# A change to a kernel

A Trainium2 kernel in Tile. Each change is traced through the code before it is run; then its result is given, and at the end why.

## The inputs

From the reference program:

~~~python
kernel_name = 'mk_adaln_d1_jaxref_r4_ba4b26'
_drawn_inputs = setup_inputs
def setup_inputs(seed: int=0):
    np.random.seed(seed)
    _w = jnp.asarray
    def _L0_attn_setup():
        import jax, jax.numpy as jnp
        import numpy as np
        NUM_HEADS = 16
        key = jax.random.key(seed)
        k1, k2, k3, k4 = jax.random.split(key, 4)
        B, N, D = (4, 512, 256)
        inputs = jax.random.normal(k1, (B, N, D), dtype=jnp.float32)
        w_in = jax.random.normal(k2, (3 * D, D), dtype=jnp.float32) * D ** (-0.5)
        w_out = jax.random.normal(k3, (D, D), dtype=jnp.float32) * D ** (-0.5)
        b_out = jax.random.normal(k4, (D,), dtype=jnp.float32) * 0.02
        return {'inputs': inputs, 'w_in': w_in, 'w_out': w_out, 'b_out': b_out}
    _L0_attn_in = _L0_attn_setup()
    def _L0_ffn_setup():
        import jax, jax.numpy as jnp
        import numpy as np
        DIM = 256
        def _reference_tuple_inner(x, W_r, W_k, W_v, mu_r, mu_k):
            B, T, C = x.shape
            x_prev = jnp.concatenate([jnp.zeros((B, 1, C), x.dtype), x[:, :-1, :]], axis=1)
            xr = mu_r * x + (1.0 - mu_r) * x_prev
            xk = mu_k * x + (1.0 - mu_k) * x_prev
            r = jax.nn.sigmoid(jnp.einsum('btc,dc->btd', xr, W_r))
            k = jnp.einsum('btc,dc->btd', xk, W_k)
            k_act = jnp.square(jax.nn.relu(k))
            out = r * jnp.einsum('btc,dc->btd', k_act, W_v)
            new_state = x[:, -1, :]
            return (out, new_state)
        key = jax.random.key(seed)
        ks = jax.random.split(key, 6)
        B, T, C = (8, 512, DIM)
        x = jax.random.normal(ks[0], (B, T, C), dtype=jnp.float32)
        s = 1.0 / np.sqrt(C)
        W_r = jax.random.uniform(ks[1], (C, C), jnp.float32, -s, s)
        W_k = jax.random.uniform(ks[2], (C, C), jnp.float32, -s, s)
        W_v = jax.random.uniform(ks[3], (C, C), jnp.float32, -s, s)
        mu_r = jax.random.uniform(ks[4], (C,), jnp.float32)
        mu_k = jax.random.uniform(ks[5], (C,), jnp.float32)
        return {'x': x, 'W_r': W_r, 'W_k': W_k, 'W_v': W_v, 'mu_r': mu_r, 'mu_k': mu_k}
    _L0_ffn_in = _L0_ffn_setup()
    _L0_c = _w((lambda *s: np.random.randn(*s).astype(np.float32) * 0.05)(8, 256))
    _L0_wmod = _w((lambda *s: np.random.randn(*s).astype(np.float32) * 0.05)(256, 6 * 256) * 256 ** (-0.5))
    _d = {'L0_attn_inputs': _L0_attn_in['inputs'], 'L0_attn_w_in': _L0_attn_in['w_in'], 'L0_attn_w_out': _L0_attn_in['w_out'], 'L0_attn_b_out': _L0_attn_in['b_out'], 'L0_ffn_W_r': _L0_ffn_in['W_r'], 'L0_ffn_W_k': _L0_ffn_in['W_k'], 'L0_ffn_W_v': _L0_ffn_in['W_v'], 'L0_ffn_mu_r': _L0_ffn_in['mu_r'], 'L0_ffn_mu_k': _L0_ffn_in['mu_k'], 'L0_c': _L0_c, 'L0_wmod': _L0_wmod}
    _x0 = _d['L0_attn_inputs']
    _d['L0_attn_inputs'] = jax.random.normal(jax.random.fold_in(jax.random.key(seed), 1), (8, 1024, 256), dtype=_x0.dtype)
    del _x0
    return _d
def setup_inputs(seed=0):
    import zlib
    import numpy as np
    out = dict(_drawn_inputs(seed))
    spreads = {}
    factors = {'L0_attn_b_out': 25.454,
     'L0_ffn_W_r': 8.0,
     'L0_ffn_W_k': 3.02,
     'L0_ffn_W_v': 2.769,
     'L0_ffn_mu_r': 8.0,
     'L0_ffn_mu_k': 5.006}
    for name, (base, spread) in spreads.items():
        noise = np.random.default_rng([zlib.crc32(name.encode()), seed]).standard_normal(out[name].shape)
        drawn = base * np.exp(spread * noise) if base else spread * noise
        out[name] = jnp.asarray(drawn.astype(out[name].dtype))
    for name, factor in factors.items():
        out[name] = (out[name] * factor).astype(out[name].dtype)
    return out
~~~

## The kernel

This version passes the check below. Parts that the changes do not touch are left out, as marked.

~~~python
from contextlib import ExitStack
import concourse.bass as bass
import concourse.tile as tile
from concourse import mybir
from concourse.masks import make_identity
from concourse._compat import with_exitstack
F32 = mybir.dt.float32
AF = mybir.ActivationFunctionType
ALU = mybir.AluOpType
AX = mybir.AxisListType
PSUM = bass.MemoryType.PSUM
P = 128
B, N, D = 8, 1024, 256
H, HD = 16, 16
DC = D // P
CW = 512
NC = N // CW
NT = CW // P
HG = 4
NG = H // HG
ST = 32
SP = 8
EPS = 1e-5
SCALE = HD**-0.5
MASKED = -1e30
VW = H * (HD + 1) + ST - HD - 1
KEPT = 4
DIAGONAL = [(0,), (1,), (2, 3)]
STEPS = (
    [(0, i, True) for i in DIAGONAL]
    + [(1, (i,), False) for i in range(NT)]
    + [(1, i, True) for i in DIAGONAL]
)
FIRST, WHOLE, LAST = range(3), range(3, 7), range(7, 10)
LAG = len(STEPS)
GROUP_ENDS = {2: (0, 1, 2), 4: (3, 4), 6: (5, 6), 9: (7, 8, 9)}
@with_exitstack
def adaln_block(
    ctx: ExitStack,
    tc: tile.TileContext,
    x: bass.AP,
    wqk: bass.AP,
    wv: bass.AP,
    wo: bass.AP,
# ... lines 45 to 53 left out
):
    nc = tc.nc
    const = ctx.enter_context(tc.tile_pool(name="const", bufs=1))
    sb = ctx.enter_context(tc.tile_pool(name="sb", bufs=1))
    dram = ctx.enter_context(tc.tile_pool(name="dram", bufs=1, space=bass.MemoryType.DRAM))
    ps_t = ctx.enter_context(tc.tile_pool(name="ps_t", bufs=4, space=PSUM))
    ps_s = ctx.enter_context(tc.tile_pool(name="ps_s", bufs=2, space=PSUM))
    def bank(name):
        return ps_t.tile([P, CW], F32, tag="t", name=name)
    issued = {}
    strict = [False]
    class InOrder:
        def __init__(self, engine, always=False):
            self.engine, self.always = engine, always
        def __getattr__(self, name):
            f = getattr(self.engine, name)
            def g(*args, **kwargs):
                made = f(*args, **kwargs)
                if self.always or strict[0]:
                    before = issued.get(id(self))
                    if before:
                        tc.add_manual_dep(
                            made.ins,
                            before.name,
                            mybir.DependencyInfo(
                                mybir.DependencyClass.NoSync, mybir.DependencyReason.DATA
                            ),
                            reason="in order",
                        )
                    issued[id(self)] = made.ins
                return made
            return g
    pe, dve, act = InOrder(nc.tensor, True), InOrder(nc.vector), InOrder(nc.scalar)
    pool, sync = InOrder(nc.gpsimd), InOrder(nc.sync)
    clock = [-1]
    due = []
    def later(f, steps=1, urgent=False):
        if strict[0]:
            due.append((clock[0] + steps, not urgent, f))
        else:
            f()
    def transfers():
        some = sorted((d for d in due if d[0] <= clock[0]), key=lambda d: d[1])
        due[:] = [d for d in due if d[0] > clock[0]]
        for _, _, f in some:
            f()
    A = {(b, c): {} for b in range(B) for c in range(NC)}
    G = [dict() for _ in range(B)]
    U = [dict() for _ in range(B * NG)]
    def tokens(ap, b, c):
        return ap[b, c * CW : (c + 1) * CW, :].rearrange("(t p) d -> p t d", p=P)
    def load_xa(b, c):
        place = dict(tag="xb", bufs=3) if (b, c) == (0, 1) else dict(tag="xa")
        A[b, c]["xa"] = sb.tile([P, NT, D], F32, name=f"xa{b}_{c}", **place)
        sync.dma_start(A[b, c]["xa"], tokens(x, b, c))
    load_xa(0, 0)
    def load(ap, cols, name):
        t = const.tile([P, DC, cols], F32, tag=name, name=name)
        sync.dma_start(t, ap.rearrange("(c p) e -> p c e", p=P))
        return t
    scT = load(cT, B, "scT")
    wm = []
    for n, k in enumerate((0, 1, 3, 4)):
        wm.append(sb.tile([P, DC, D], F32, tag="w", bufs=8, name=f"wm{n}"))
        if n < 2:
            sync.dma_start(
                wm[n], wmod[:, k * D : (k + 1) * D].rearrange("(c p) e -> p c e", p=P)
            )
    padded = []
    for c in range(DC):
        padded.append(
            sb.tile([P, 2 * H, ST], F32, tag="mix", bufs=2, name=f"padded{c}")
        )
        sync.dma_start(
            padded[c], wqk[c * P : (c + 1) * P, :].rearrange("p (h e) -> p h e", e=ST)
        )
    load_xa(0, 1)
    for n, k in ((2, 3), (3, 4)):
        sync.dma_start(
            wm[n], wmod[:, k * D : (k + 1) * D].rearrange("(c p) e -> p c e", p=P)
        )
    wqk_sb = const.tile([P, DC, 2 * D], F32, tag="wqk_sb", name="wqk_sb")
    wv_sb = load(wv, D, "wv_sb")
    wgate = const.tile([P, DC, 2, D], F32, tag="wgate", name="wgate")
    for n, k in enumerate((2, 5)):
        sync.dma_start(
            wgate[:, :, n, :],
            wmod[:, k * D : (k + 1) * D].rearrange("(c p) e -> p c e", p=P),
# ... lines 142 to 146 left out
    mus = const.tile([P, 2, DC], F32, tag="mus", name="mus")
    for n, mu in enumerate((mu_r, mu_k)):
        sync.dma_start(mus[:, n, :], mu.rearrange("(c p) -> p c", p=P))
    b_bc = const.tile([P, D], F32, tag="b_bc", name="b_bc")
    sync.dma_start(b_bc, b_out.partition_broadcast(P))
    ident = const.tile([P, P], F32, tag="ident", name="ident")
    make_identity(nc, ident)
    m_half = const.tile([P, NT], F32, tag="m_half", name="m_half")
    pool.memset(m_half, -0.5)
    q_of, k_of = [], []
    for u in range(KEPT):
        q_of.append(const.tile([P, N], F32, tag=f"q{u}", name=f"q{u}"))
        k_of.append(const.tile([P, N], F32, tag=f"k{u}", name=f"k{u}"))
    zero = const.tile([P, 1], F32, tag="zero", name="zero")
    one = const.tile([P, 1], F32, tag="one", name="one")
    pool.memset(zero, 0.0)
    pool.memset(one, 1.0)
    def clear_strips(u, engine=None):
        if engine is None:
            act.copy(q_of[u], zero.to_broadcast([P, N]))
            act.copy(k_of[u], one.to_broadcast([P, N]))
        else:
            engine.memset(q_of[u], 0.0)
            engine.memset(k_of[u], 1.0)
    v_of = []
    for n in range(2 * NC):
        v_of.append(const.tile([P, NT, VW], F32, tag=f"v{n}", name=f"v{n}"))
    padded_of = [
        [
            [
                dram.tile([NC, 2 * HG, ST, CW], F32, tag=f"pad{m}{n}{half}", name=f"pad{m}{n}{half}")
                for half in range(2)
            ]
# ... lines 180 to 183 left out
    def clear_dram(m, half):
        for n, of in enumerate((q_of[3], k_of[3])):
            for c in range(NC):
                sync.dma_start(padded_of[m][n][half][c, :, HD:, :], of[:, :CW])
    def clear_v(n):
        to = v_of[n].rearrange("p t e -> p (t e)")
        act.copy(to, one.to_broadcast([P, NT * VW]))
    def strips(t):
        return t.rearrange("(j s) n -> j s n", s=ST)
    def row_of(t):
        return strips(t)[:, HD, :]
    def v_tile(b, i):
        return v_of[(b * NC + i // NT) % (2 * NC)][:, i % NT]
    modT = const.tile([P, 4, DC, B], F32, tag="modT", name="modT")
    sg = const.tile([P, DC, B], F32, tag="sg", name="sg")
    act.activation(sg, scT, AF.Tanh, scale=0.5)
    dve.tensor_scalar(sg, sg, 1.0, 0.5, ALU.add, ALU.mult)
    dve.tensor_mul(scT, scT, sg)
    def modulation(n0):
        pm = bank(f"pm{n0}")
        for n in (n0, n0 + 1):
            for f in range(DC):
                at = ((n - n0) * DC + f) * B
                for c in range(DC):
                    pe.matmul(
                        pm[:, at : at + B],
                        wm[n][:, c, f * P : (f + 1) * P],
                        scT[:, c, :],
                        start=(c == 0),
                        stop=(c == DC - 1),
                    )
        dve.tensor_copy(
            modT[:, n0 : n0 + 2].rearrange("p k f b -> p (k f b)"), pm[:, : 2 * DC * B]
        )
        dve.tensor_scalar_add(modT[:, n0 + 1], modT[:, n0 + 1], 1.0)
    SHIFT_A, SCALE_A, SHIFT_B, SCALE_B = range(4)
    gates_of = dram.tile([B, 2 * D], F32, tag="gates", name="gates")
    def gates():
        pg = bank("pg")
        for c in range(DC):
            pe.matmul(
                pg[:B, :],
                scT[:, c, :],
                wgate[:, c].rearrange("p n e -> p (n e)"),
                start=(c == 0),
                stop=(c == DC - 1),
            )
        both = sb.tile([B, 2, 2 * D], F32, tag="h", bufs=2, name="gates")
        sign, gate = both[:, 0, :], both[:, 1, :]
        act.activation(gate, pg[:B, :], AF.Abs)
        dve.tensor_scalar(sign, pg[:B, :], 0.0, 2.0, ALU.is_ge, ALU.mult)
        dve.tensor_scalar_max(gate, gate, 0.25)
        dve.scalar_tensor_tensor(gate, sign, -1.0, gate, ALU.add, ALU.mult)
        dve.tensor_scalar_mul(gate[:, D:], gate[:, D:], 0.5)
        later(lambda: sync.dma_start(gates_of, gate))
    def rows_of_gates(b):
        G[b]["gates"] = sb.tile([P, 2 * D], F32, tag="gates", name=f"gates{b}")
        sync.dma_start(G[b]["gates"], gates_of[b, :].partition_broadcast(P))
    def fold(b, n):
        gate = G[b]["gates"]
        name, of = (("wo", wo_sb), ("wv", wfv_sb))[n]
        G[b][name] = sb.tile([P, DC, D], F32, tag=f"{name}b", bufs=2, name=f"{name}b{b}")
        for c in range(DC):
            pool.tensor_mul(G[b][name][:, c, :], of[:, c, :], gate[:, n * D : (n + 1) * D])
        if n == 0:
            G[b]["bias"] = sb.tile([P, D], F32, tag="biasb", bufs=2, name=f"biasb{b}")
            pool.tensor_mul(G[b]["bias"], b_bc, gate[:, :D])
    def statistics(xt, S, tag, half):
        if half == 0:
            S["st"] = sb.tile([P, NT, 6], F32, tag="st", bufs=2, name=f"st{tag}")
            S["mv"] = sb.tile([P, NT, 2], F32, tag="mv", bufs=2, name=f"mv{tag}")
            S["rs"] = sb.tile([P, NT], F32, tag="rs", bufs=2, name=f"rs{tag}")
            S["away"] = sb.tile([P, NT], F32, tag="away", bufs=2, name=f"away{tag}")
        st, mv, rs = S["st"], S["mv"], S["rs"]
        for t in (2 * half, 2 * half + 1):
            dve.bn_stats(st[:, t, :], xt[:, t, :])
            dve.bn_aggr(mv[:, t, :], st[:, t, :])
        of = slice(2 * half, 2 * half + 2)
        dve.tensor_scalar_add(rs[:, of], mv[:, of, 1], EPS)
        pool.tensor_tensor(rs[:, of], rs[:, of], m_half[:, of], ALU.pow)
        away = S["away"][:, of]
        pool.tensor_mul(away, mv[:, of, 0], rs[:, of])
        pool.tensor_scalar_mul(away, away, -1.0)
    def normalise(xt, S, tag, half):
        if half == 0:
            S["h"] = sb.tile([P, NT, D], F32, tag="h", bufs=2, name=f"h{tag}")
        h, mv, rs = S["h"], S["mv"], S["rs"]
        for t in (2 * half, 2 * half + 1):
            if strict[0]:
                act.activation(
                    h[:, t, :],
                    xt[:, t, :],
                    AF.Identity,
                    bias=S["away"][:, t : t + 1],
                    scale=rs[:, t : t + 1],
                )
            else:
                dve.tensor_scalar(
                    h[:, t, :],
# ... lines 283 to 285 left out
                    ALU.subtract,
                    ALU.mult,
                )
    def transposed(h, to, b, d, shift, scale, name):
        pt = bank(name)
        for t in range(NT):
            pe.transpose(
                pt[:, t * P : (t + 1) * P], h[:, t, d * P : (d + 1) * P], ident
            )
        act.activation(
            to,
            pt,
            AF.Identity,
            bias=modT[:, shift, d, b : b + 1],
            scale=modT[:, scale, d, b : b + 1],
        )
    def rows(to, lhs, rhs, ts):
        for n, t in enumerate(ts):
            for d in range(DC):
                pe.matmul(
                    to[:, n * D : (n + 1) * D],
                    lhs[:, d, t * P : (t + 1) * P],
                    rhs[:, d, :],
                    start=(d == 0),
                    stop=(d == DC - 1),
                )
    def prep(b, c):
        S = A[b, c]
        def stats(half):
            statistics(S["xa"], S, f"a{b}_{c}", half)
        def norm(half):
            normalise(S["xa"], S, f"a{b}_{c}", half)
            if half == 0:
                return
            nxt = b * NC + c + 1
            if 1 < nxt < B * NC:
                later(lambda: load_xa(nxt // NC, nxt % NC))
        def turn():
            S["hT"] = sb.tile([P, DC, CW], F32, tag="hT", bufs=2, name=f"hT{b}_{c}")
            for d in range(DC):
                name = f"pta{b}_{c}_{d}"
                transposed(S["h"], S["hT"][:, d, :], b, d, SHIFT_A, SCALE_A, name)
        def qk(n, half):
            pq = bank(f"pq{b}_{c}_{n}_{half}")
            at = n * D + half * P
            for d in range(DC):
                pe.matmul(
                    pq,
                    wqk_sb[:, d, at : at + P],
                    S["hT"][:, d, :],
                    start=(d == 0),
                    stop=(d == DC - 1),
                )
            w = sb.tile([P, CW], F32, tag="qk", bufs=2, name=f"qk{b}_{c}_{n}_{half}")
            if n == 0:
                act.mul(w, pq, SCALE)
            else:
                act.copy(w, pq)
            def to_strips():
                queue = act if n else sync
                for g2 in range(2):
                    to = (q_of, k_of)[n][(b * NG + 2 * half + g2) % KEPT]
                    for j in range(HG):
                        queue.dma_start(
                            to[j * ST : j * ST + HD, c * CW : (c + 1) * CW],
                            w[(g2 * HG + j) * HD : (g2 * HG + j + 1) * HD, :],
                        )
            if b or half:
                later(lambda: sync.dma_start(padded_of[b % 2][n][half][c, :, :HD, :], w))
            else:
                to_strips()
        def v(t0):
            pv = bank(f"pv{b}_{c}_{t0}")
            rows(pv, S["hT"], wv_sb, (t0, t0 + 1))
            to = v_of[(b * NC + c) % (2 * NC)]
            act.copy(
                to[:, t0 : t0 + 2, : H * (HD + 1)].rearrange(
                    "p t (h e) -> p t h e", e=HD + 1
                )[:, :, :, :HD],
                pv.rearrange("p (t h e) -> p t h e", t=2, e=HD),
            )
        return dict(
            stats0=lambda: stats(0),
            stats1=lambda: stats(1),
            norm0=lambda: norm(0),
            norm1=lambda: norm(1),
            turn=turn,
            q0=lambda: qk(0, 0),
            k0=lambda: qk(1, 0),
            q1=lambda: qk(0, 1),
            k1=lambda: qk(1, 1),
            v0=lambda: v(0),
            v2=lambda: v(2),
        )
    def to_chip(u):
        b, g = divmod(u, NG)
        for n, of in enumerate((q_of, k_of)):
            heads = slice(g % 2 * HG, (g % 2 + 1) * HG)
            sync.dma_start(
                of[u % KEPT].rearrange("p (c n) -> p c n", c=NC),
                padded_of[b % 2][n][g // 2][:, heads].rearrange("c h s n -> (h s) c n"),
            )
    def maxima(u, k, half):
        c, tiles, diagonal = STEPS[k]
        V = U[u]
        q, kk = q_of[u % KEPT], k_of[u % KEPT]
        if ("max", c) not in V:
            V["max", c] = sb.tile(
                [P, c + 1, HG * NT], F32, tag=f"max{c}", bufs=2, name=f"max{u}_{c}"
            )
        mx = V["max", c][:, 0 if diagonal else 1]
        js = (2 * half, 2 * half + 1)
        pp = ps_s.tile([P, 2, CW], F32, tag="s", name=f"pp{u}_{k}_{half}")
        parts, at = [], 0
        for i in tiles:
            t = NT - 1 - i if diagonal else i
            n = (t + 1) * P if diagonal else CW
            parts.append((t, slice(at, at + n)))
            at += n
        def products(m):
            if m >= len(parts):
                return
            t, cols = parts[m]
            q0 = c * CW + t * P
            k0 = c * CW if diagonal else 0
            for n2, j in enumerate(js):
                rs = slice(j * ST, (j + 1) * ST)
                pe.matmul(
                    pp[:, n2, cols],
                    q[rs, q0 : q0 + P],
                    kk[rs, k0 : k0 + cols.stop - cols.start],
                    start=True,
                    stop=True,
                )
        def largest():
            for t, cols in parts:
                n = cols.stop - cols.start
                to = mx[:, t * HG + js[0] : t * HG + js[0] + 2]
                if diagonal:
                    for n2 in range(2):
                        dve.tensor_tensor_reduce(
                            out=pp[:, n2, cols],
                            in0=pp[:, n2, cols],
                            in1=mask[:, CW - n :],
                            scale=1.0,
                            scalar=-3e38,
                            op0=ALU.add,
                            op1=ALU.max,
                            accum_out=to[:, n2 : n2 + 1],
                        )
                else:
                    dve.tensor_reduce(to, pp[:, :, cols], AX.X, ALU.max)
        return products, largest
    def join(u, c):
        V = U[u]
        if c:
            mx = V["max", c]
            dve.tensor_max(mx[:, 0], mx[:, 0], mx[:, 1])
    def subtract(u, c):
        V = U[u]
        mx = V["max", c]
        pt = bank(f"pmx{u}_{c}")
        for t in range(NT):
            pe.transpose(
                pt[:HG, t * P : (t + 1) * P], mx[:, 0, t * HG : (t + 1) * HG], ident
            )
        row = sb.tile([HG, CW], F32, tag="mrow", name=f"mrow{u}_{c}")
        act.mul(row, pt[:HG, :], -1.0)
        later(
            lambda: sync.dma_start(row_of(q_of[u % KEPT])[:, c * CW : (c + 1) * CW], row),
            urgent=True,
        )
    def parts_of(k):
        c, tiles, diagonal = STEPS[k]
        parts, at = [], 0
        for i in tiles:
            lo = i * P if diagonal else 0
            parts.append((c * NT + i if diagonal else i, lo, slice(at, at + CW - lo)))
            at += CW - lo
        return parts, at
    def weights(u, k, half):
        c, _, diagonal = STEPS[k]
        V = U[u]
        q, kk = q_of[u % KEPT], k_of[u % KEPT]
        js = (2 * half, 2 * half + 1)
        pw = [ps_t.tile([P, CW], F32, tag="t", name=f"pw{u}_{k}_{j}") for j in js]
        parts, total = parts_of(k)
        def products(m):
            if m >= len(parts):
                return
            kt, lo, cols = parts[m]
            for n2, j in enumerate(js):
                rs = slice(j * ST, (j + 1) * ST)
                pe.matmul(
                    pw[n2][:, cols],
                    kk[rs, kt * P : (kt + 1) * P],
                    q[rs, c * CW + lo : (c + 1) * CW],
                    start=True,
                    stop=True,
                )
        def exponentials():
            w = sb.tile([P, 2, CW], F32, tag="w", bufs=8, name=f"w{u}_{k}_{half}")
            for n2 in range(2):
                act.activation(w[:, n2, :total], pw[n2][:, :total], AF.Exp)
            if diagonal:
                blocks = len(parts)
                on = w.rearrange("p h (m q) -> p h m q", q=CW // 2)[:, :, :blocks, :P]
                pool.affine_select(
                    out=on,
                    in_=on,
                    pattern=[[0, 2], [0, blocks], [1, P]],
                    compare_op=ALU.is_ge,
                    fill=0.0,
                    base=0,
# ... lines 500 to 503 left out
    def attend(u, k):
        c = STEPS[k][0]
        V = U[u]
        b, g = divmod(u, NG)
# ... lines 508 to 510 left out
        for m, (at, kt, lo, cols) in enumerate(parts):
# ... lines 512 to 519 left out
        if ("o", c) not in V:
            V["o", c] = sb.tile([P, CW], F32, tag="o", bufs=3, name=f"o{u}_{c}")
            act.copy(V["o", c], po)
        elif strict[0]:
            more = sb.tile([P, CW], F32, tag="more", bufs=2, name=f"more{u}_{k}")
# ... lines 525 to 528 left out
    def gather(u, c):
        V = U[u]
        b, g = divmod(u, NG)
        S = A[b, c]
        if g == 0:
            S["oT"] = sb.tile([P, DC, CW], F32, tag=f"oT{c}", bufs=2, name=f"oT{b}_{c}")
        if g % 2 == 0:
            S["od"] = dram.tile([2 * HG, ST, CW], F32, tag="od", bufs=4, name=f"od{u}_{c}")
        od = S["od"][(g % 2) * HG : (g % 2 + 1) * HG]
        sync.dma_start(od.rearrange("h s n -> (h s) n"), V["o", c])
        at = (g % 2) * HG * HD
# ... lines 540 to 542 left out
    def gather_last(u, c):
        o = U[u]["o", c]
        b, g = divmod(u, NG)
        pt = bank(f"psum{u}")
        for t in range(NT):
            pe.transpose(pt[:, t * P : (t + 1) * P], o[:, t * P : (t + 1) * P], ident)
        inv = sb.tile([P, NT, HG], F32, tag="few", bufs=2, name=f"inv{u}")
        dve.reciprocal(inv, pt.rearrange("p (t j s) -> p t j s", t=NT, s=ST)[:, :, :, HD])
        wide = sb.tile([P, NT, HG, ST], F32, tag="over", bufs=2, name=f"wide{u}")
# ... lines 552 to 568 left out
    def spread_sums(b, c, d):
        S = A[b, c]
        S["few", d] = sb.tile([2 * HG * SP, CW // SP], F32, tag="few", bufs=2, name=f"few{b}_{c}_{d}")
        sync.dma_start(S["few", d], S["od"][:, HD, :].rearrange("h (s q) -> h s q", s=SP))
    def invert(b, c, d):
        few = A[b, c]["few", d]
        dve.reciprocal(few, few)
    def write_over(b, c, d):
        S = A[b, c]
        over = dram.tile([2 * HG, CW], F32, tag="over", bufs=4, name=f"over{b}_{c}_{d}")
        sync.dma_start(over.rearrange("h (s q) -> (h s) q", s=SP), S["few", d])
        S["overs", d] = over
    def read_over(b, c, d):
        S = A[b, c]
        S["over", d] = sb.tile([P, CW], F32, tag="over", bufs=2, name=f"ov{b}_{c}_{d}")
        sync.dma_start(
            S["over", d],
            S["overs", d].unsqueeze(1).to_broadcast([2 * HG, HD, CW]),
        )
    def divide(b, c, d):
        S = A[b, c]
        pool.tensor_mul(S["oT"][:, d, :], S["oT"][:, d, :], S["over", d])
    def post(b, c):
        S = A[b, c]
        before = {}
        def load_xb():
            S["x"] = sb.tile([P, NT, D], F32, tag="xb", bufs=3, name=f"xb{b}_{c}")
            sync.dma_start(S["x"], tokens(x, b, c))
        def bias():
            for t in range(NT):
                pool.tensor_add(S["x"][:, t, :], S["x"][:, t, :], G[b]["bias"])
        def flat(t0):
            return S["x"][:, t0 : t0 + 2, :].rearrange("p t e -> p (t e)")
        def project(t0):
            py = bank(f"py{b}_{c}_{t0}")
            rows(py, S["oT"], G[b]["wo"], (t0, t0 + 1))
            dve.tensor_add(flat(t0), flat(t0), py)
        def stats(half):
            statistics(S["x"], S, f"b{b}_{c}", half)
        def norm(half):
            normalise(S["x"], S, f"b{b}_{c}", half)
        def turn():
            S["h2T"] = sb.tile([P, DC, CW + 1], F32, tag="h2T", name=f"h2T{b}_{c}")
            if c == 0:
                pool.memset(S["h2T"][:, :, 0:1], 0.0)
            else:
                pool.tensor_copy(S["h2T"][:, :, 0:1], A[b, 0]["edge"])
            for d in range(DC):
                to = S["h2T"][:, d, 1:]
                transposed(S["h"], to, b, d, SHIFT_B, SCALE_B, f"ptb{b}_{c}_{d}")
        def mix():
            if c == 0:
                S["edge"] = sb.tile([P, DC, 1], F32, tag="edge", name=f"edge{b}")
                pool.tensor_copy(S["edge"], S["h2T"][:, :, CW:])
            S["step"] = sb.tile([P, DC, CW], F32, tag="step", name=f"step{b}_{c}")
            S["mix"] = sb.tile([P, DC, CW], F32, tag="mix", bufs=2, name=f"mix{b}_{c}")
            for d in range(DC):
                pool.tensor_sub(
                    S["step"][:, d, :], S["h2T"][:, d, 1:], S["h2T"][:, d, :CW]
                )
        def mixed(n, d):
            dve.scalar_tensor_tensor(
                (S["mix"], S["step"])[n][:, d, :],
                S["step"][:, d, :],
                mus[:, n, d : d + 1],
                S["h2T"][:, d, :CW],
                ALU.mult,
                ALU.add,
            )
        def receptance(t0):
            pr = bank(f"pr{b}_{c}_{t0}")
            rows(pr, S["mix"], wr_sb, (t0, t0 + 1))
            r = sb.tile([P, CW], F32, tag="r", bufs=2, name=f"r{b}_{c}_{t0}")
            act.activation(r, pr, AF.Tanh, scale=0.5)
            S["r", t0] = r
        def key(e):
# ... lines 645 to 653 left out
            if e == 0:
                S["ka"] = sb.tile([P, DC, CW], F32, tag="mix", bufs=2, name=f"ka{b}_{c}")
# ... lines 656 to 658 left out
        def value(t0):
            pv = bank(f"pkv{b}_{c}_{t0}")
            rows(pv, S["ka"], G[b]["wv"], (t0, t0 + 1))
            r = S["r", t0]
            dve.scalar_tensor_tensor(r, r, 1.0, pv, ALU.add, ALU.mult)
            pool.tensor_add(flat(t0), flat(t0), r)
            if t0:
                later(lambda: sync.dma_start(tokens(out, b, c), S["x"]))
        def tail():
            def both(f):
                f(0)
                f(1)
            def columns(half):
                return slice(half * CW // 2, (half + 1) * CW // 2)
            both(lambda half: project(2 * half))
            st = sb.tile([P, NT, 6], F32, tag="st", bufs=2, name="st_last")
            mv = sb.tile([P, NT, 2], F32, tag="mv", bufs=2, name="mv_last")
            rs = sb.tile([P, NT], F32, tag="rs", bufs=2, name="rs_last")
            h = sb.tile([P, NT, D], F32, tag="h", bufs=2, name="h_last")
# ... lines 678 to 695 left out
            h2T = sb.tile([P, DC, CW + 1], F32, tag="h2T", name="h2T_last")
# ... lines 697 to 715 left out
            step = sb.tile([P, DC, CW], F32, tag="step", name="step_last")
            S["mix"] = sb.tile([P, DC, CW], F32, tag="mix", bufs=2, name="mix_last")
# ... lines 718 to 736 left out
            S["ka"] = sb.tile([P, DC, CW], F32, tag="mix", bufs=2, name="ka_last")
            def keys(half):
# ... lines 739 to 749 left out
                ka = S["ka"][:, :, of]
                act.activation(ka, pk, AF.Relu)
                dve.tensor_mul(ka, ka, ka)
            both(lambda half: (receptance(2 * half), keys(half)))
            def values(half):
                t0 = 2 * half
                pv = bank(f"pkv_last{half}")
                rows(pv, S["ka"], G[b]["wv"], (t0, t0 + 1))
                r = S["r", t0]
                dve.scalar_tensor_tensor(r, r, 1.0, pv, ALU.add, ALU.mult)
                dve.tensor_add(flat(t0), flat(t0), r)
                (sync, act)[half].dma_start(
                    tokens(out, b, c)[:, t0 : t0 + 2, :], S["x"][:, t0 : t0 + 2, :]
                )
            both(values)
        return dict(
            load=load_xb,
            bias=bias,
            project0=lambda: project(0),
            project2=lambda: project(2),
            stats0=lambda: stats(0),
            stats1=lambda: stats(1),
            norm0=lambda: norm(0),
            norm1=lambda: norm(1),
            turn=turn,
            mix=mix,
            mixed00=lambda: mixed(0, 0),
# ... lines 777 to 788 left out
    def step(T, T1, S, now, fill):
        alone = not (T and S)
        clock[0] = now
        transfers()
        parts = []
        for half in range(2):
            if T:
                parts.append((half, weights(*T, half)))
            if S:
                parts.append((half, maxima(*S, half if alone else 1 - half)))
        for half in range(1 if alone else 2):
            some = [p for at, p in parts if alone or at == half]
            for m in range(2):
                for products, _ in some:
                    products(m)
            for _, after in some:
                after()
        while soon and soon[0][0] <= now:
            soon.pop(0)[1]()
        for f in fill:
            f()
        if T1 and T1[1] in GROUP_ENDS:
            finish(T1, now)
        if S:
            u, c = S[0], STEPS[S[1]][0]
            left[u, c] = left.get((u, c), sum(c == other for other, _, _ in STEPS)) - 1
            if left[u, c] == 0:
                join(u, c)
                soon.append((now + 1, lambda: subtract(u, c)))
        soon.sort(key=lambda z: z[0])
    def finish(T, now):
        u, k = T
        attend(u, k)
        c = STEPS[k][0]
        if k == ends[u, c][-1]:
            b, g = divmod(u, NG)
            if u >= B * NG - 2 and c:
                soon.append((now + 1, lambda: gather_last(u, c)))
                return
            soon.append((now + 1, lambda: gather(u, c)))
            if g % 2:
                for n, f in enumerate((spread_sums, invert, write_over, read_over)):
                    soon.append((now + 2 + n, lambda f=f: f(b, c, g // 2)))
                soon.append((now + 7, lambda: divide(b, c, g // 2)))
    left = {}
    n_fill = NG * len(STEPS)
    units = [(u, k) for u in range(B * NG) for k in range(len(STEPS))]
    order_s, order_t = list(units), list(units)
    y, z = B * NG - 2, B * NG - 1
    order_s[-2 * LAG :] = [
        *[(y, k) for k in (*FIRST, *WHOLE)],
        *[(z, k) for k in FIRST],
        *[(y, k) for k in LAST],
        *[(z, k) for k in (*LAST, *WHOLE)],
    ]
    order_t[-2 * LAG :] = [
        *[(y, k) for k in FIRST],
        *[(z, k) for k in FIRST],
# ... lines 847 to 850 left out
    for u, k in order_t:
        ends.setdefault((u, STEPS[k][0]), []).append(k)
    slots, early = ([[] for _ in range(len(units) + LAG)] for _ in range(2))
    POST = """
    -12 x.load; -6 x.bias; 4 x.project0; 5 x.stats0; 6 x.project2; 8 y.load; 13 x.norm0; 13 y.bias;
    13 x.stats1; 14 x.norm1; 14 y.project0; 15 x.turn; 15 y.stats0; 16 y.norm0; 16 x.mix;
    16 y.project2; 17 x.mixed00; 18 x.mixed01; 19 x.mixed10; 19 x.mixed11; 21 x.receptance0;
    22 x.receptance2; 23 y.stats1; 24 y.norm1; 24 x.key0; 25 y.turn; 26 x.key1; 26 y.mix;
    27 y.mixed00; 28 x.value0; 28 y.mixed01; 29 y.mixed10; 29 y.mixed11; 31 x.value2;
    32 y.receptance0; 34 y.receptance2; 36 y.key0; 38 y.key1; 41 y.value0; 49 y.value2
    """
    POST_LAST = """
    -12 x.load; -6 x.bias; 4 x.project0; 5 x.stats0; 6 x.project2; 8 y.load; 8 x.stats1; 9 x.norm0;
    10 x.norm1; 10 y.bias; 11 x.turn; 12 x.mix; 13 x.mixed00; 14 y.project0; 13 x.mixed01;
    14 x.mixed10; 15 x.mixed11; 16 y.project2; 16 y.stats0; 18 x.receptance0; 18 y.stats1;
    19 x.receptance2; 19 y.norm0; 20 y.norm1; 21 x.key0; 21 y.turn; 22 x.key1; 22 y.mix;
    23 y.mixed00; 24 x.value0; 23 y.mixed01; 24 y.mixed10; 25 y.mixed11; 26 x.value2;
    28 y.receptance0; 29 y.receptance2; 31 y.key0; 32 y.key1; 34 y.value0; 36 y.value2
    """
    PREP = """
    -7 m.stats0; -7 m.stats1; -6 m.norm0; -5 m.norm1; -4 m.turn; -1 m.q0; -1 m.k0; 2 m.q1;
    3 n.stats0; 3 n.stats1; 4 n.norm0; 5 n.norm1; 6 n.turn; 8 m.k1; 11 m.v0; 12 m.v2; 18 n.q0;
    18 n.k0; 19 n.q1; 19 n.k1; 29 n.v0; 29 n.v2
    """
    GATES = "20 rows; 23 fold0; 33 fold1"
    START = """
    0 n.turn; 0 n.q0; 0 n.k0; 2 m.q1; 2 m.k1; 3 m.v0; 3 m.v2; 4 n.q1; 4 n.k1; 6 n.v0; 6 n.v2
    """
    END = """
    28 x.load; 30 x.bias; 34 x.project0; 34 x.project2; 35 x.stats0; 35 x.stats1; 36 x.norm0; 36 x.norm1;
    37 x.turn; 37 x.mix; 38 x.mixed00; 38 x.mixed01; 38 x.mixed10; 38 x.mixed11; 38 y.load; 39 y.bias; 39 x.receptance0;
    39 x.receptance2
    """
    def place(table, at, **of):
        for item in table.split(";"):
            n, name = item.split()
            whose, _, what = name.rpartition(".")
            f = of[whose][what] if whose else of[what]
            (early if what.startswith("norm") else slots)[at + int(n)].append(f)
    first, second = prep(0, 0), prep(0, 1)
    place(START, 0, m=first, n=second)
    for n, m, half in ((1, 0, 1), (4, 1, 0), (6, 1, 1), (8, 0, 0)):
        slots[n].append(lambda m=m, half=half: clear_dram(m, half))
    slots[5].append(lambda: modulation(2))
    slots[7].append(gates)
    slots[6].append(lambda: clear_v(2))
    slots[7].append(lambda: clear_v(3))
    for u in range(2, B * NG):
        n = max((u - 3) * len(STEPS) + LAG + 1, LAG + u)
        if u >= NG and u % NG == 0:
            n += len(STEPS)
        slots[n].append(lambda u=u: to_chip(u))
    ready = {}
    for b in range(B):
        at = LAG + b * n_fill
        ready[b] = post(b, 0), post(b, 1)
        if b:
            place(POST if b < B - 1 else POST_LAST, at, x=ready[b - 1][0], y=ready[b - 1][1])
        if b < B - 1:
            place(PREP, at, m=prep(b + 1, 0), n=prep(b + 1, 1))
        place(
            GATES,
            at if b < B - 1 else at - LAG,
            rows=lambda b=b: rows_of_gates(b),
            fold0=lambda b=b: fold(b, 0),
            fold1=lambda b=b: fold(b, 1),
        )
    place(END, at, x=ready[b][0], y=ready[b][1])
    mask = const.tile([P, CW], F32, tag="mask", name="mask")
    pool.memset(mask, 0.0)
    pool.affine_select(
        out=mask,
        in_=mask,
        pattern=[[-1, CW]],
        compare_op=ALU.is_ge,
        fill=MASKED,
        base=CW - P,
        channel_multiplier=1,
    )
    clear_strips(0, dve)
    clear_strips(1, pool)
    clear_strips(3)
    for n in range(2):
        clear_v(n)
    first["stats0"](), first["stats1"]()
    first["norm0"](), first["norm1"]()
    modulation(0)
    for c in range(DC):
        act.copy(
            wqk_sb[:, c, :].rearrange("p (h e) -> p h e", e=HD), padded[c][:, :, :HD]
        )
    for f in ("turn", "q0", "k0"):
        first[f]()
    for f in ("stats0", "stats1", "norm0", "norm1"):
        second[f]()
    strict[0] = True
    for now, f in enumerate(e + f for e, f in zip(early, slots)):
        step(
            order_t[now - LAG] if now >= LAG else None,
            order_t[now - LAG - 1] if now > LAG else None,
            order_s[now] if now < len(order_s) else None,
            now,
            f,
        )
    strict[0] = False
    finish(order_t[-1], len(slots))
    strict[0] = True
    while soon or due:
        clock[0] += 1
        transfers()
        while soon and soon[0][0] <= clock[0]:
            soon.pop(0)[1]()
    strict[0] = False
    for f in ("key0", "key1", "value0", "value2"):
        ready[B - 1][0][f]()
# ... lines 966 to 978 left out
):
# ... lines 980 to 982 left out
    w_in = np.asarray(L0_attn_w_in)
    qk = np.zeros((2, H, ST, D), w_in.dtype)
    qk[:, :, :HD] = w_in[: 2 * D].reshape(2, H, HD, D)
    given = {
        "x": L0_attn_inputs,
        "wqk": qk.reshape(2 * H * ST, D).T,
        "wv": w_in[2 * D :].T,
        "wo": np.asarray(L0_attn_w_out).T,
# ... lines 991 to 998 left out
    }
    nc = bacc.Bacc("TRN2", target_bir_lowering=False, num_devices=1)
    arrays, args = {}, []
    for name, a in given.items():
        a = np.ascontiguousarray(a)
        arrays[f"in_{name}"] = a
        args.append(
            nc.dram_tensor(
# ... lines 1007 to 1009 left out
    args.append(nc.dram_tensor("out_0", (B, N, D), F32, kind="ExternalOutput").ap())
# ... lines 1011 to 1015 left out
~~~

## The check

Each version is built for the chip and then run in the instruction-level simulator with its race detector on. The run must end, and the outputs must be finite and agree with the reference within bounds. A version can fail by a data race, a semaphore race, a deadlock, NaN or inf, wrong values, a read of memory that it has not written, or a refusal by the build. The simulator fills memory that was never written with NaN and refuses most reads of bytes that still belong to an earlier tile. Tile gives a tile its slot at its first write; tiles of one tag take their slots in the order in which the code first writes them, while other ready work may be reordered; a deadlock over slots is found when the kernel is built.

## Change 1, to the kernel above

~~~diff
--- before.py
+++ after.py
@@ -62,6 +62,7 @@
         return ps_t.tile([P, CW], F32, tag="t", name=name)
     issued = {}
     strict = [False]
+    start = [False]
     class InOrder:
         def __init__(self, engine, always=False):
             self.engine, self.always = engine, always
@@ -69,7 +70,7 @@
             f = getattr(self.engine, name)
             def g(*args, **kwargs):
                 made = f(*args, **kwargs)
-                if self.always or strict[0]:
+                if self.always or strict[0] or start[0]:
                     before = issued.get(id(self))
                     if before:
                         tc.add_manual_dep(
@@ -124,10 +125,15 @@
         padded.append(
             sb.tile([P, 2 * H, ST], F32, tag="mix", bufs=2, name=f"padded{c}")
         )
-        sync.dma_start(
-            padded[c], wqk[c * P : (c + 1) * P, :].rearrange("p (h e) -> p h e", e=ST)
-        )
+    of_padded = wqk.rearrange("(c p) (h e) -> c p h e", p=P, e=ST)
+    def load_padded(heads):
+        for n in range(2):
+            of = slice(n * H + heads.start, n * H + heads.stop)
+            for c in range(DC):
+                sync.dma_start(padded[c][:, of, :], of_padded[c, :, of, :])
+    load_padded(slice(0, HG))
     load_xa(0, 1)
+    load_padded(slice(HG, H))
     for n, k in ((2, 3), (3, 4)):
         sync.dma_start(
             wm[n], wmod[:, k * D : (k + 1) * D].rearrange("(c p) e -> p c e", p=P)
@@ -161,13 +167,9 @@
     one = const.tile([P, 1], F32, tag="one", name="one")
     pool.memset(zero, 0.0)
     pool.memset(one, 1.0)
-    def clear_strips(u, engine=None):
-        if engine is None:
-            act.copy(q_of[u], zero.to_broadcast([P, N]))
-            act.copy(k_of[u], one.to_broadcast([P, N]))
-        else:
-            engine.memset(q_of[u], 0.0)
-            engine.memset(k_of[u], 1.0)
+    def clear_strips(u):
+        act.copy(q_of[u], zero.to_broadcast([P, N]))
+        act.copy(k_of[u], one.to_broadcast([P, N]))
     v_of = []
     for n in range(2 * NC):
         v_of.append(const.tile([P, NT, VW], F32, tag=f"v{n}", name=f"v{n}"))
@@ -196,9 +198,6 @@
         return v_of[(b * NC + i // NT) % (2 * NC)][:, i % NT]
     modT = const.tile([P, 4, DC, B], F32, tag="modT", name="modT")
     sg = const.tile([P, DC, B], F32, tag="sg", name="sg")
-    act.activation(sg, scT, AF.Tanh, scale=0.5)
-    dve.tensor_scalar(sg, sg, 1.0, 0.5, ALU.add, ALU.mult)
-    dve.tensor_mul(scT, scT, sg)
     def modulation(n0):
         pm = bank(f"pm{n0}")
         for n in (n0, n0 + 1):
@@ -231,10 +230,12 @@
         both = sb.tile([B, 2, 2 * D], F32, tag="h", bufs=2, name="gates")
         sign, gate = both[:, 0, :], both[:, 1, :]
         act.activation(gate, pg[:B, :], AF.Abs)
-        dve.tensor_scalar(sign, pg[:B, :], 0.0, 2.0, ALU.is_ge, ALU.mult)
-        dve.tensor_scalar_max(gate, gate, 0.25)
-        dve.scalar_tensor_tensor(gate, sign, -1.0, gate, ALU.add, ALU.mult)
-        dve.tensor_scalar_mul(gate[:, D:], gate[:, D:], 0.5)
+        act.copy(sign, pg[:B, :])
+        pool.tensor_scalar(sign, sign, 0.0, 2.0, ALU.is_ge, ALU.mult)
+        pool.tensor_scalar_max(gate, gate, 0.25)
+        pool.tensor_scalar_add(sign, sign, -1.0)
+        pool.tensor_mul(gate, gate, sign)
+        pool.tensor_scalar_mul(gate[:, D:], gate[:, D:], 0.5)
         later(lambda: sync.dma_start(gates_of, gate))
     def rows_of_gates(b):
         G[b]["gates"] = sb.tile([P, 2 * D], F32, tag="gates", name=f"gates{b}")
@@ -341,19 +342,7 @@
                 act.mul(w, pq, SCALE)
             else:
                 act.copy(w, pq)
-            def to_strips():
-                queue = act if n else sync
-                for g2 in range(2):
-                    to = (q_of, k_of)[n][(b * NG + 2 * half + g2) % KEPT]
-                    for j in range(HG):
-                        queue.dma_start(
-                            to[j * ST : j * ST + HD, c * CW : (c + 1) * CW],
-                            w[(g2 * HG + j) * HD : (g2 * HG + j + 1) * HD, :],
-                        )
-            if b or half:
-                later(lambda: sync.dma_start(padded_of[b % 2][n][half][c, :, :HD, :], w))
-            else:
-                to_strips()
+            later(lambda: sync.dma_start(padded_of[b % 2][n][half][c, :, :HD, :], w))
         def v(t0):
             pv = bank(f"pv{b}_{c}_{t0}")
             rows(pv, S["hT"], wv_sb, (t0, t0 + 1))
@@ -377,6 +366,21 @@
             v0=lambda: v(0),
             v2=lambda: v(2),
         )
+    def direct(c, n, g):
+        pq = bank(f"pd{c}_{n}_{g}")
+        for d in range(DC):
+            pe.matmul(
+                pq,
+                padded[d][:, n * H + g * HG : n * H + (g + 1) * HG, :].rearrange("p h e -> p (h e)"),
+                A[0, c]["hT"][:, d, :],
+                start=(d == 0),
+                stop=(d == DC - 1),
+            )
+        to = (q_of, k_of)[n][g][:, c * CW : (c + 1) * CW]
+        if n == 0:
+            act.mul(to, pq, SCALE)
+        else:
+            act.activation(to, pq, AF.Identity, bias=below)
     def to_chip(u):
         b, g = divmod(u, NG)
         for n, of in enumerate((q_of, k_of)):
@@ -874,7 +878,12 @@
     """
     GATES = "20 rows; 23 fold0; 33 fold1"
     START = """
-    0 n.turn; 0 n.q0; 0 n.k0; 2 m.q1; 2 m.k1; 3 m.v0; 3 m.v2; 4 n.q1; 4 n.k1; 6 n.v0; 6 n.v2
+    0 n.turn; 7 m.v0; 8 m.v2; 10 m.q1; 11 m.k1; 12 n.v0; 13 n.v2; 14 n.q1; 15 n.k1
+    """
+    PREP_FIRST = """
+    0 m.stats0; 1 m.stats1; 2 m.norm0; 3 m.norm1; 4 m.turn; 5 n.stats0; 6 n.stats1; 6 m.q0;
+    7 n.norm0; 8 m.k0; 8 n.norm1; 9 n.turn; 11 n.q0; 12 n.k0; 14 m.v0; 16 m.v2; 18 m.q1; 19 m.k1;
+    21 n.q1; 22 n.k1; 28 n.v0; 29 n.v2
     """
     END = """
     28 x.load; 30 x.bias; 34 x.project0; 34 x.project2; 35 x.stats0; 35 x.stats1; 36 x.norm0; 36 x.norm1;
@@ -889,14 +898,17 @@
             (early if what.startswith("norm") else slots)[at + int(n)].append(f)
     first, second = prep(0, 0), prep(0, 1)
     place(START, 0, m=first, n=second)
+    for n, of in enumerate(((1, 0, 0), (1, 1, 0), (0, 0, 1), (0, 1, 1), (1, 0, 1), (1, 1, 1))):
+        slots[1 + n].append(lambda of=of: direct(*of))
+    slots[9].append(lambda: compact())
     for n, m, half in ((1, 0, 1), (4, 1, 0), (6, 1, 1), (8, 0, 0)):
         slots[n].append(lambda m=m, half=half: clear_dram(m, half))
-    slots[5].append(lambda: modulation(2))
-    slots[7].append(gates)
+    slots[16].append(gates)
+    slots[20].append(lambda: modulation(2))
     slots[6].append(lambda: clear_v(2))
     slots[7].append(lambda: clear_v(3))
     for u in range(2, B * NG):
-        n = max((u - 3) * len(STEPS) + LAG + 1, LAG + u)
+        n = max((u - 3) * len(STEPS) + LAG + 1, LAG + u + 5)
         if u >= NG and u % NG == 0:
             n += len(STEPS)
         slots[n].append(lambda u=u: to_chip(u))
@@ -907,7 +919,7 @@
         if b:
             place(POST if b < B - 1 else POST_LAST, at, x=ready[b - 1][0], y=ready[b - 1][1])
         if b < B - 1:
-            place(PREP, at, m=prep(b + 1, 0), n=prep(b + 1, 1))
+            place(PREP if b else PREP_FIRST, at, m=prep(b + 1, 0), n=prep(b + 1, 1))
         place(
             GATES,
             at if b < B - 1 else at - LAG,
@@ -927,22 +939,35 @@
         base=CW - P,
         channel_multiplier=1,
     )
-    clear_strips(0, dve)
-    clear_strips(1, pool)
+    below = const.tile([P, 1], F32, tag="below", name="below")
+    def warm(count, name):
+        pt = bank(name)
+        for n in range(count):
+            pe.matmul(pt[:, :P], ident, ident, start=True, stop=True)
+    def compact():
+        for c in range(DC):
+            act.copy(
+                wqk_sb[:, c, :].rearrange("p (h e) -> p h e", e=HD), padded[c][:, :, :HD]
+            )
+    start[0] = True
+    dve.tensor_reduce(
+        below, ident.rearrange("p (j m s) -> p j m s", m=2, s=HD)[:, :, 1, :], AX.XY, ALU.add
+    )
     clear_strips(3)
+    warm(18, "warm0")
+    act.activation(sg, scT, AF.Tanh, scale=0.5)
+    dve.tensor_scalar(sg, sg, 1.0, 0.5, ALU.add, ALU.mult)
+    dve.tensor_mul(scT, scT, sg)
     for n in range(2):
         clear_v(n)
     first["stats0"](), first["stats1"]()
     first["norm0"](), first["norm1"]()
     modulation(0)
-    for c in range(DC):
-        act.copy(
-            wqk_sb[:, c, :].rearrange("p (h e) -> p h e", e=HD), padded[c][:, :, :HD]
-        )
-    for f in ("turn", "q0", "k0"):
-        first[f]()
+    first["turn"]()
+    direct(0, 0, 0), direct(0, 1, 0)
     for f in ("stats0", "stats1", "norm0", "norm1"):
         second[f]()
+    start[0] = False
     strict[0] = True
     for now, f in enumerate(e + f for e, f in zip(early, slots)):
         step(
~~~

### Trace

1. Hunks in order.
- `start` flag: `InOrder` also chains same-engine instructions in the prologue.
- `padded` (tag "mix", bufs=2) is loaded in head slices.
- `clear_strips` loses its engine branch.
- The silu on `scT` moves later.
- `gates`: arithmetic moves from dve to act and pool.
- `to_strips` is removed; `qk` always writes `padded_of`.
- New `direct`: matmul from `padded` into a "t" bank, then to `q_of`/`k_of[0..1]`.
- New START and PREP_FIRST tables; `direct` at slots 1-6, `compact` 9, `gates` 16, `modulation(2)` 20; `to_chip` offset +5.
- New `below`, `warm`; strips 0 and 1 are no longer cleared.

2. `load_padded`: `slice(0,4)` gives heads 0:4 and 16:20; `slice(4,16)` gives 4:16 and 20:32. All 32 are covered for both c.

3. `direct` values. The host zero-fills `qk` beyond HD, so the [128,128] lhsT gives zeros on rows 16-31 of each strip. q gets 0 there, as the old clear gave. `below` sums `ident` columns with (j=4, m=1, s=16), so it is 1 where p mod 32 ≥ 16, and k gets 1 there. All 128 partitions are written, replacing the clear. `below` is written by the dve reduce before `direct(0,1,0)`.

4. `direct` timing. Arguments are (c,n,g). Within `step`, `maxima` precedes `fill`. Unit 0 steps 0-2 are c=0, written in the prologue. Step 3 has c=1, q0=512, k0=0: needs q c=1, written at slot 1. Step 7 needs k c=1, slot 2. Unit 1 starts at now 10; slots 3-6 are earlier. `subtract(0,0)` runs at now 3 with its DMA at 4; `subtract(0,1)` at 10. No `direct` overwrites a max row afterwards. `A[0,1]["hT"]` comes from `n.turn` at 0; hT slots are reused at 14 and 19, after `m.v2` at 8 and `n.k1` at 15.

5. `compact` at slot 9 writes `wqk_sb`; the first reader is `m.q1` at 10. It is the last reader of `padded`, well before the first `mix` tile of POST.

6. v tiles. `attend` runs for T1 = `order_t[now-11]` at group ends: k=2 at now 13, k=4 at 15, k=6 at 17, k=9 at 20. Chunk 0 v is written at 7 and 8, chunk 1 at 12 and 13. For b=1, v writes at 24, 26, 38, 39 follow `clear_v` at 6 and 7 and precede attends from 53.

7. `to_chip(2)`: n = max(1, 17) = 17. It reads `padded_of[0][n][1]`. Writers: q1/k1 at 10, 11, 14, 15, with DMAs by `later` at 11, 12, 15, 16; `clear_dram(0,1)` at 1. First use is now 20. `to_chip(3)`: max(11, 18) = 18, after the last `clear_dram` read of `q_of[3]` at 8. `to_chip(4)`: 21+10 = 31; b=1 half 0 is written at 16, 18, 21, 22 plus one. `to_chip(5)` = 31, `to_chip(6)` = 41 against half 1 at 28-33. u=4 overwrites strip 0, last read by weights at 19; u=5 overwrites strip 1, last read at 29.

8. PREP_FIRST `m.stats0` at 10 reads `xa` of (1,0), requested by `second` `norm1` in the prologue, where `later` runs at once. `m.norm1` at 13 defers the next load to 14; `n.stats0` is at 15. Norm items go in `early`: `m.norm0` 12 follows stats0 10, `n.norm0` 17 follows 15, `n.norm1` 18 follows 16. `n.norm0` allocates `h` after `m.turn` at 14.

9. Tag "w", bufs=8: does moving `modulation(2)` from 5 to 20 starve it? `wm[2]` and `wm[3]` are written by DMA in the prologue and are now held until the matmuls of `modulation(2)`, traced in the fill of step 20. `wm[0..1]` free after `modulation(0)`. Six slots remain for `exponentials`, which allocates two "w" tiles per step from now 10.
Releases come from `attend`, whose reads are partly left out; `GROUP_ENDS` states the groups: (0,1,2), (3,4), (5,6), (7,8,9).
- now 10-12: k=0,1,2 take 6 tiles. With 2 held, all 8 slots are full.
- now 13: `weights` of k=3 is traced first: its products on pe, then `exponentials` needs slots 7 and 8 beyond the six. `finish(T1)` with k=2 is traced at the end of that step and frees the six.
That count of 6+2 = 8 matches `bufs=8`: the passing code needs all eight slots at this point.

10. Is that a cycle or only a stall? Streams are chained in trace order while `strict[0]` holds. At now 13 both T and S exist, so the loop runs per half: pe products for half 0, act `exponentials` for half 0 (tile A), then half 1 (tile B), then fill, then `attend`. Tile A's first write waits for a slot. Holders: `wm[2..3]`, freed at step 20's pe matmuls, and the six w tiles, freed by `attend`'s pe matmuls. Can pe reach `attend` without the act exponentials?
- Half 1 products of `weights` need two more "t" banks. `ps_t` has 4: half 0 takes 2, half 1 takes 2, all held until the blocked exps read them.
- Fill at 13 is `n.v2` (`bank("pv")` on pe) from START, and `m.norm1` on act. `n.v2` needs a fifth "t" bank and is chained on pe before `attend`. None frees until act writes tile A.
- `attend` also produces `po`; its allocation is left out, and the cycle does not depend on it.
So pe waits at `pv` for a bank, the banks wait on the exps, the exps wait for a "w" slot, and every "w" slot waits on pe matmuls chained after `pv`. The pe chain is unconditional (`InOrder(nc.tensor, True)`), so the scheduler cannot move `attend` or `modulation(2)` forward. The cycle is closed.

11. Check of the count at earlier steps: now 0-9 have T None, so no "w" tiles; `gates` uses tag "h". At now 12 the sixth tile fits. Now 13 is the first shortage. In the passing code `modulation(2)` at 5 freed both `wm` slots before now 10.

12. Remaining places.
- `gates` at 16: `act.copy(sign, pg)` moves PSUM to SBUF, so pool operands `sign` and `gate` are SBUF only; the Trainium skill, "GPSIMD Engine Reference", states that GPSIMD has no PSUM access. The value is gate·(2·[x≥0]−1), as before. Whether pool accepts `is_ge` in `tensor_scalar`, the Trainium skill does not say. The "h" slot: (1,0) h is freed at 14, so `both` fits. `gates_of` is written at 17, read at 30.
- `warm`: 18 matmuls into one bank tile with no reader; values unused.
- The silu precedes `modulation(0)`; `SHIFT_B` is first read at step 65.
- The chained prologue adds only edges in trace order; the prologue's "t" banks each have readers traced right after.

13. Weighing. The data paths of `direct`, `to_chip` and the tables close. The shortage of "w" slots at now 13 follows from the printed lines on every schedule, and a deadlock over slots is found at build. A refusal of a pool operation is possible but unsupported. The forecast is a deadlock.

Verdict before the run: it deadlocks (chance of passing: 6 in 100).

### Result

The version deadlocked.

~~~text
DeadlockException: Deadlock detected!
Tile w0_3_0_602 (needed by I-603, InstActivation from kernel.py::72) is waiting for a slot of tag 'w' of pool 'sb' (bufs=8); all of that tag's slots are held by w0_0_0_462, w0_0_1_472, w0_1_0_514, w0_1_1_524, w0_2_0_558, w0_2_1_574, wm2_77, wm3_78.
Tile pmx1_0_614 (needed by I-615, InstMatmult from kernel.py::72) is waiting for a slot of tag 't' of pool 'ps_t' (bufs=4); all of that tag's slots are held by pw0_3_0_591, pw0_3_1_592, pw0_3_2_595, pw0_3_3_596.
If the tiles on a line above must be live at the same time, raise bufs= for their tag or give some of them another tag.
  line 1036, in kernel: with tile.TileContext(nc) as tc:
~~~

## Trying a fix

Steps 9 to 11 found it. The first message line is w0_3_0 at now 13 against six w0 tiles plus wm2 and wm3; the second, pmx1_0, waits behind its undrained pw0_3 banks. modulation(2) must read wm2 and wm3 before step 13, so slot 9 serves.

~~~diff
--- before.py
+++ after.py
@@ -905,5 +905,5 @@
         slots[n].append(lambda m=m, half=half: clear_dram(m, half))
     slots[16].append(gates)
-    slots[20].append(lambda: modulation(2))
+    slots[9].append(lambda: modulation(2))
     slots[6].append(lambda: clear_v(2))
     slots[7].append(lambda: clear_v(3))
~~~

At slot 9 no unit has weights yet, so the modulation frees two of the eight w slots before step 10; six are filled by step 12, two at step 13, whose attend frees six. Its one t bank is drained by the dve copy traced with it, and direct and compact use no w slot. The h and qk tags also close by count. The remaining risk is numeric or a build refusal of the new pool or reduce forms, hidden by the deadlock. Chance of passing: 86 in 100.

The patched version passed the check.

The run confirms that the patch cures the fault: the build ends and the outputs agree (in the simulator, not on a chip). It gives up one part of the change, the deferral of `modulation(2)` to step 20; the rest stays. "whose attend frees six" rests on left-out lines of `attend`, a guess that the try did not mark as one. No run tested the later slots 10 to 12. The printed lines show no second place to mend.

## Why change 1 failed

The rule comes from the message and the code: tiles of one tag that must be live together cannot outnumber `bufs`. Before the change, `modulation(2)` stood at slot 5, so both `wm` tiles were read before the first `exponentials`. The chain on pe put the releasing reads, those of `attend` at step 13 and of `modulation(2)` at step 20, behind the transpose of `subtract(1, 0)`. That transpose needs a "t" bank, and all four are held until the blocked `exponentials` read them.

On a chip. The build stops while the instructions are being ordered, so no program exists and nothing reaches a chip.

The trace in hindsight. Steps 9 and 11 decided it, with the count and the step at which the slots run out.

Step 10 names the wrong blocked link: "pe waits at `pv` for a bank". It waits earlier, at the transpose of `subtract(1, 0)`, which `step` queued at now 12, right after `join(1, 0)`, for now 13 and which is traced before `fill`. The cycle is otherwise the same.

Step 12 says that the prologue's "t" banks "each have readers traced right after". That is false: `warm0` has none.

Step 4 checks the reuse of the first hT slot at 14 against `m.v2` at 8. The last reader of that tile is `m.k1` at 11, which still comes before 14.

Step 9 rested on the partly left-out `attend` for the release of the six tiles.

The patched version keeps the pool `is_ge` line and passes, which settles step 12's doubt for the build and the simulator. The trace named no second fault, and the run showed none.

To carry over. When the last reader of a tile is moved later in a schedule table, count the live tiles of its tag against `bufs` at every step up to the new position. Where engines are chained in trace order, follow everything traced between the blocked write and the releasing read, deferred queues such as `soon` included.
